# A change to a kernel

A Trainium2 kernel in Tile for eight cores. Each change is traced through the code before it is run; then its result is given, and at the end why.

## The inputs

From the reference program:

~~~python
kernel_name = 'mk_decoder_preln_d1_seqx_r8_8033e1'
~~~

The reference program's inputs, by name, type and shape, before any split over the cores:

~~~text
x: bfloat16 [8, 256, 128]
ctx_1024: bfloat16 [8, 1601, 128]
fside_BxS2_0: bfloat16 [8, 1601]
L0_attn_WQ_w: bfloat16 [128, 128]
L0_attn_WQ_b: bfloat16 [128]
L0_attn_WK_w: bfloat16 [128, 128]
L0_attn_WK_b: bfloat16 [128]
L0_attn_WV_w: bfloat16 [128, 128]
L0_attn_WV_b: bfloat16 [128]
L0_attn_Wo_w: bfloat16 [128, 128]
L0_attn_Wo_b: bfloat16 [128]
L0_xattn_wq: bfloat16 [128, 128]
L0_xattn_bq: bfloat16 [128]
L0_xattn_wk: bfloat16 [128, 128]
L0_xattn_bk: bfloat16 [128]
L0_xattn_wv: bfloat16 [128, 128]
L0_xattn_bv: bfloat16 [128]
L0_xattn_wo: bfloat16 [128, 128]
L0_xattn_bo: bfloat16 [128]
L0_ffn_gate_w: bfloat16 [8, 128]
L0_ffn_w_gate: bfloat16 [8, 128, 256]
L0_ffn_w_up: bfloat16 [8, 128, 256]
L0_ffn_w_down: bfloat16 [8, 256, 128]
~~~

## The kernel

This version passes the check below.

~~~python
import numpy as np
import ml_dtypes
from concourse import mybir, bass
BF = mybir.dt.bfloat16
F16 = mybir.dt.float16
F32 = mybir.dt.float32
ENG = mybir.EngineType
ALU = mybir.AluOpType
ACT = mybir.ActivationFunctionType
SCALE = float(1.0 / np.sqrt(8.0))
SHIFT = 24.0
NEG = -60000.0
B8 = ("core_a", "core_b", "hbm")
def input_shard_spec():
    return {
        "x": (B8, None, None),
        "ctx_1024": (B8, None, None),
        "fside_BxS2_0": (B8, None),
    }
def _tables():
    d = np.arange(128)
    j = d % 8
    perm = np.zeros((128, 128), np.float32)
    for e in range(128):
        if e % 8 < 4:
            perm[e + 4, e] = -1.0
        else:
            perm[e - 4, e] = 1.0
    eye = np.eye(128, dtype=np.float32)
    freq = 1.0 / 10000.0 ** (2.0 * np.arange(4) / 8.0)
    ang = freq[j % 4][:, None] * np.arange(256)[None, :]
    rowm = (d // 32)[:, None] == np.arange(4)[None, :]
    f32 = np.concatenate([np.cos(ang), np.sin(ang), rowm], 1).astype(np.float32)
    mask = np.where(d[:, None] > d[None, :], NEG, 0.0)
    hm = ((d // 8) % 4)[:, None, None] == np.arange(4)[None, :, None]
    hm = np.broadcast_to(hm, (128, 4, 128)).reshape(128, 512)
    hind = (d // 8)[:, None] == np.arange(16)[None, :]
    bm = d[:, None] == np.arange(16)[None, :]
    f16 = np.concatenate([eye, perm, mask, hm, hind, bm], 1).astype(np.float16)
    return f32, f16, eye.astype(ml_dtypes.bfloat16)
def kernel(tc, ins, outs):
    nc = tc.nc
    out = outs[0]
    V, S, T, G = nc.vector, nc.scalar, nc.tensor, nc.gpsimd
    t32, t16, tbf = _tables()
    d32 = nc.inline_tensor(t32, name="kt32")
    d16 = nc.inline_tensor(t16, name="kt16")
    dbf = nc.inline_tensor(tbf, name="ktbf")
    with (
        tc.sbuf_pool(name="const", bufs=1) as cp,
        tc.sbuf_pool(name="work", bufs=2) as wp,
        tc.sbuf_pool(name="pp", bufs=6) as pp,
        tc.psum_pool(name="ps", bufs=1) as ps,
    ):
        def big():
            return ps.tile([128, 1024], F32, name="big", tag="big", bufs=3)
        def small():
            return ps.tile([128, 512], F32, name="misc", tag="misc", bufs=1)
        def new_acc():
            return ps.tile([128, 512], F32, name="acc", tag="acc", bufs=1)
        ctxm = tc.manual_schedule(engines={ENG.PE, ENG.Activation, ENG.DVE, ENG.Pool, ENG.SP})
        ctxm.__enter__()
        def load(name, src, shape, eng=None, dt=BF):
            t = cp.tile(shape, dt, name=name)
            (eng or nc.sync).dma_start(out=t[:], in_=src)
            return t
        def row(n):
            return ins[n][:].rearrange("(o p) -> o p", o=1)
        def tl(name, shape, dt=F32):
            return cp.tile(shape, dt, name=name)
        tiny = tl("tiny", [128, 2])
        V.memset(tiny[:], 0.0)
        zt = tl("zt", [128, 512], F16)
        G.memset(zt[:], 0.0)
        nhalf = tl("nhalf", [128, 1])
        G.memset(nhalf[:], -0.5)
        S.activation(tiny[:, 1:2], tiny[:, 0:1], ACT.Exp)
        x_sb = tl("x_sb", [128, 2, 128], BF)
        xin = ins["x"][0].rearrange("(c p) d -> p c d", p=128)
        nc.sync.dma_start(out=x_sb[:, 0, :], in_=xin[:, 0, :])
        tb = tl("tb", [128, t16.shape[1]], F16)
        nc.sync.dma_start(out=tb[:, 0:256], in_=d16[:, 0:256])
        WK = load("WK", ins["L0_attn_WK_w"][:, :], [128, 128])
        WQ = load("WQ", ins["L0_attn_WQ_w"][:, :], [128, 128])
        nc.sync.dma_start(out=x_sb[:, 1, :], in_=xin[:, 1, :])
        vecA = tl("vecA", [2, 128], BF)
        nc.sync.dma_start(out=vecA[0:1, :], in_=row("L0_attn_WQ_b"))
        nc.sync.dma_start(out=vecA[1:2, :], in_=row("L0_attn_WK_b"))
        cs = load("cs", d32[:, :], [128, 516], dt=F32)
        WV = load("WV", ins["L0_attn_WV_w"][:, :], [128, 128])
        nc.sync.dma_start(out=tb[:, 256:], in_=d16[:, 256:])
        ctx = ins["ctx_1024"][0]
        ctxn = tl("ctxn", [128, 13, 128], BF)
        nc.sync.dma_start(out=ctxn[:, 0:12, :], in_=ctx[0:1536, :].rearrange("(p t) d -> p t d", t=12))
        IB = load("IB", dbf[:, :], [128, 128])
        vecB = tl("vecB", [4, 128], BF)
        for i, n in enumerate(["L0_attn_WV_b", "L0_xattn_bk", "L0_xattn_bq", "L0_xattn_bv"]):
            nc.sync.dma_start(out=vecB[i : i + 1, :], in_=row(n))
        Wo = load("Wo", ins["L0_attn_Wo_w"][:, :], [128, 128])
        ro1 = load("ro1", row("L0_attn_Wo_b"), [1, 128])
        wk = load("wk", ins["L0_xattn_wk"][:, :], [128, 128])
        wv = load("wv", ins["L0_xattn_wv"][:, :], [128, 128])
        wq = load("wq", ins["L0_xattn_wq"][:, :], [128, 128])
        wo = load("wo", ins["L0_xattn_wo"][:, :], [128, 128])
        ro2 = load("ro2", row("L0_xattn_bo"), [1, 128])
        nc.sync.dma_start(out=ctxn[0:65, 12, :], in_=ctx[1536:1601, :])
        gw = load("gw", ins["L0_ffn_gate_w"][:, :], [8, 128])
        wg = load("wg", ins["L0_ffn_w_gate"].rearrange("e d f -> d e f"), [128, 8, 256])
        wu = load("wu", ins["L0_ffn_w_up"].rearrange("e d f -> d e f"), [128, 8, 256])
        wd = load("wd", ins["L0_ffn_w_down"].rearrange("e (p t) d -> p e t d", t=2), [128, 8, 2, 128])
        I16, PERM, MASK = tb[:, 0:128], tb[:, 128:256], tb[:, 256:384]
        HM3 = tb[:, 384:896].rearrange("p (i q) -> p i q", i=4)
        HIND, BM = tb[:, 896:912], tb[:, 912:928]
        COS, SIN, ROWM = cs[:, 0:256], cs[:, 256:512], cs[:, 512:516]
        def warm(n, cols=512):
            p = big()
            for _ in range(n):
                T.matmul(out=p[:, 0:cols], lhsT=zt[:, 0:128], rhs=zt[:, 0:cols], start=True, stop=True, skip_group_check=True)
        warm(9)
        wl = tl("wl", [128, 14], BF)
        fs = ins["fside_BxS2_0"]
        G.dma_start(out=wl[:, 0:12], in_=fs[0, 0:1536].rearrange("(p t) -> p t", t=12))
        G.dma_start(out=wl[0:64, 12:13], in_=fs[0, 1536:1600].rearrange("(p o) -> p o", o=1))
        etile = tl("etile", [128, 8])
        G.memset(etile[:], float(np.e))
        vself = tl("vself", [128, 2, 16, 10], F16)
        V.memset(vself[:, :, :, 8:10], 1.0)
        nshift = tl("nshift", [128, 1])
        V.memset(nshift[:], -SHIFT)
        ones = tl("ones", [128, 128], BF)
        V.memset(ones[:], 1.0)
        KP = tl("KP", [128, 2, 128], BF)
        K13 = tl("K13", [128, 128], BF)
        VP = tl("VP", [128, 8, 2, 9], BF)
        def ln_stats(src, tag):
            mv = wp.tile([128, 2], F32, name="mv" + tag, tag="mv", bufs=3)
            st = wp.tile([128, 6], F32, name="st" + tag, tag="st")
            V.bn_stats(out=st[:], in_=src)
            V.bn_aggr(out=mv[:], in_=st[:])
            r = wp.tile([128, 1], F32, name="r" + tag, tag="r", bufs=3)
            V.tensor_scalar(out=r[:], in0=mv[:, 1:2], scalar1=1e-5, scalar2=None, op0=ALU.add)
            r2 = wp.tile([128, 1], F32, name="r2" + tag, tag="r2", bufs=3)
            G.tensor_tensor(out=r2[:], in0=r[:], in1=nhalf[:], op=ALU.pow)
            return mv, r2
        def ln_apply(src, mv, r2, tag):
            xn = wp.tile([128, 128], F16, name="xn" + tag, tag="xn")
            V.tensor_scalar(out=xn[:], in0=src, scalar1=mv[:, 0:1], scalar2=r2[:], op0=ALU.subtract, op1=ALU.mult)
            return xn
        def transpose_to(dst, src, eng=None):
            p = ps.tile([128, 128], F16, name="tp", tag="misc", bufs=1)
            T.transpose(out=p[:], in_=src, identity=I16)
            if eng is S:
                S.copy(out=dst, in_=p[:])
            else:
                V.tensor_copy(out=dst, in_=p[:])
        WT = tl("WT", [128, 640], BF)
        xnT = tl("xnT", [128, 256], F16)
        bqk = tl("bqk", [128, 2], BF)
        colB = tl("colB", [128, 4])
        ln = [None, None]
        ln[0] = ln_stats(x_sb[:, 0, :], "a0")
        wt = big()
        T.matmul(out=wt[:, 0:256], lhsT=WK[:], rhs=tb[:, 0:256], start=True, stop=True)
        T.matmul(out=wt[:, 256:512], lhsT=WQ[:], rhs=tb[:, 0:256], start=True, stop=True)
        S.copy(out=WT[:, 0:512], in_=wt[:, 0:512])
        ln[1] = ln_stats(x_sb[:, 1, :], "a1")
        m = small()
        T.matmul(out=m[:, 0:2], lhsT=vecA[0:2, :], rhs=I16[0:2, 0:2], start=True, stop=True)
        xn = [None, None]
        xn[0] = ln_apply(x_sb[:, 0, :], *ln[0], "a0")
        V.tensor_copy(out=bqk[:], in_=m[:, 0:2])
        prs = [None, None]
        def qkv_T(c):
            transpose_to(xnT[:, c * 128 : (c + 1) * 128], xn[c][:])
        def qkv_bias(c):
            pr = prs[c] = big()
            for i, (mat, b) in enumerate([(I16, 1), (I16, 0), (PERM, 1), (PERM, 0)]):
                o = (i // 2) * 512 + (i % 2) * 128
                T.matmul(out=pr[:, o : o + 128], lhsT=mat, rhs=bqk[:, b : b + 1].to_broadcast([128, 128]), start=i % 2 == 0, stop=False, skip_group_check=True)
        def qkv_proj(c):
            pr = prs[c]
            cc = slice(c * 128, (c + 1) * 128)
            for i, w in enumerate([0, 2, 1, 3]):
                o = (i // 2) * 512 + (i % 2) * 128
                T.matmul(out=pr[:, o : o + 128], lhsT=WT[:, w * 128 : (w + 1) * 128], rhs=xnT[:, cc], start=False, stop=True, skip_group_check=True)
        rope = tl("rope", [128, 2, 2, 128], F16)
        Qc = [tl(f"qc{c}", [128, 4, 128], F16) for c in range(2)]
        def qkv_rope(c):
            cc = slice(c * 128, (c + 1) * 128)
            pr = prs[c]
            ta = wp.tile([128, 2, 128], F32, name="ta")
            tb2 = wp.tile([128, 2, 128], F32, name="tb2")
            cb = COS[:, cc].unsqueeze(1).to_broadcast([128, 2, 128])
            sb = SIN[:, cc].unsqueeze(1).to_broadcast([128, 2, 128])
            V.tensor_tensor(out=ta[:], in0=pr[:, 0:256].rearrange("p (i q) -> p i q", i=2), in1=cb, op=ALU.mult)
            V.tensor_tensor(out=tb2[:], in0=pr[:, 512:768].rearrange("p (i q) -> p i q", i=2), in1=sb, op=ALU.mult)
            V.tensor_tensor(out=rope[:, c], in0=ta[:], in1=tb2[:], op=ALU.add)
            V.tensor_tensor(out=Qc[c][:], in0=rope[:, c, 1, :].unsqueeze(1).to_broadcast([128, 4, 128]), in1=HM3, op=ALU.mult)
        def qkv_v(c):
            vp = small()
            T.matmul(out=vp[:, 0:128], lhsT=xnT[:, c * 128 : (c + 1) * 128], rhs=WT[:, 512:640], start=True, stop=True)
            S.copy(out=vself[:, c, :, 0:8], in_=vp[:, 0:128].rearrange("p (h j) -> p h j", h=16))
        def s_mask(sc):
            for u in range(2):
                T.matmul(out=sc[:, u * 512 : (u + 1) * 512], lhsT=I16, rhs=MASK.unsqueeze(1).to_broadcast([128, 4, 128]), start=True, stop=False)
        def s_scores(sc, c, kt, half):
            for u in range(2):
                r = slice(64 * half + 32 * u, 64 * half + 32 * u + 32)
                T.matmul(out=sc[:, u * 512 : (u + 1) * 512], lhsT=rope[r, kt, 0, :], rhs=Qc[c][r].rearrange("p i q -> p (i q)"), start=kt != c, stop=True)
        def s_exp(sc):
            P = pp.tile([128, 1024], BF, name="P", tag="P")
            S.activation(P[:], sc[:], ACT.Exp, scale=SCALE, bias=nshift[:])
            return P
        def s_av(acc, P, kt, half, first):
            for hh in range(8):
                h = half * 8 + hh
                T.matmul(out=acc[:, h * 10 : h * 10 + 10], lhsT=P[:, hh * 128 : (hh + 1) * 128], rhs=vself[:, kt, h, :], start=first and hh == 0, stop=True, skip_group_check=True)
        xb = tl("xb", [128, 2, 128])
        bo2 = tl("bo2", [128, 128])
        WoT = tl("WoT", [128, 128], BF)
        x1 = tl("x1", [128, 2, 128])
        x2 = tl("x2", [128, 2, 128])
        xb2 = tl("xb2", [128, 2, 128])
        y = tl("y", [128, 2, 128], BF)
        QX = [tl(f"qx{c}", [128, 4, 128], F16) for c in range(2)]
        QU = [tl(f"qu{c}", [128, 128], F16) for c in range(2)]
        okt = tl("okt", [128, 4, 2, 16])
        def fin(acc, w, base, wT, dst, tag, k):
            st = {}
            def f1():
                r = wp.tile([128, 16], F32, name="rc" + tag, tag="rc")
                a3 = acc[:, 0 : 16 * w].rearrange("p (h j) -> p h j", h=16)
                V.reciprocal(out=r[:], in_=a3[:, :, 8])
                at = st["at"] = wp.tile([128, 16, 8], F16, name="at" + tag, tag="at")
                V.tensor_tensor(out=at[:], in0=a3[:, :, 0:8], in1=r[:].unsqueeze(2).to_broadcast([128, 16, 8]), op=ALU.mult)
                st["r"] = r
            def f2():
                st["aT"] = wp.tile([128, 128], F16, name="aT" + tag, tag="aT")
                transpose_to(st["aT"][:], st["at"][:].rearrange("p h j -> p (h j)"))
            def f3():
                o = small()
                T.matmul(out=o[:, 0:128], lhsT=st["aT"][:], rhs=wT, start=True, stop=True)
                V.tensor_tensor(out=dst, in0=base, in1=o[:, 0:128], op=ALU.add)
            return [f1, f2, f3]
        def to_q(c):
            st = {}
            def q1():
                st["ln"] = ln_stats(x1[:, c, :], f"b{c}")
            def q2():
                st["xn"] = ln_apply(x1[:, c, :], *st["ln"], f"b{c}")
            def xb_():
                G.tensor_tensor(out=xb2[:, c, :], in0=x1[:, c, :], in1=bo2[:], op=ALU.add)
            def q3():
                st["xT"] = wp.tile([128, 128], F16, name="x1T", tag="x1T")
                transpose_to(st["xT"][:], st["xn"][:])
            def q4():
                q = small()
                T.matmul(out=q[:, 0:128], lhsT=wq[:], rhs=st["xT"][:], start=True, stop=True)
                V.tensor_scalar(out=QU[c][:], in0=q[:, 0:128], scalar1=colB[:, 2:3], scalar2=None, op0=ALU.add)
                V.tensor_tensor(out=QX[c][:], in0=QU[c][:].unsqueeze(1).to_broadcast([128, 4, 128]), in1=HM3, op=ALU.mult)
            return [q1, q2, q3, q4, xb_]
        ctxT = tl("ctxT", [128, 14, 128], BF)
        KTr = tl("KTr", [128, 14, 128], BF)
        KTM = tl("KTM", [128, 4, 1536], BF)
        VX = tl("VX", [128, 12, 16, 9], BF)
        V13 = tl("V13", [128, 16, 9], BF)
        wf = tl("wf", [128, 14])
        gwT = tl("gwT", [128, 8], BF)
        def kv(b, ev=None):
            cT = ctxT[:, b * 4 : b * 4 + 4, :].rearrange("p t k -> p (t k)")
            kr = KTr[:, b * 4 : b * 4 + 4, :].rearrange("p t k -> p (t k)")
            def k1():
                p = ps.tile([128, 4, 128], BF, name="ctp", tag="misc", bufs=1)
                for t in range(4):
                    T.transpose(out=p[:, t, :], in_=ctxn[:, b * 4 + t, :], identity=IB[:])
                (S.copy if ev is S else V.tensor_copy)(out=ctxT[:, b * 4 : b * 4 + 4, :], in_=p[:])
            def k2():
                p = small()
                T.matmul(out=p[:], lhsT=wk[:], rhs=cT, start=True, stop=True)
                if ev is S:
                    S.activation(kr, p[:], ACT.Identity, bias=colB[:, 1:2])
                else:
                    V.tensor_scalar(out=kr, in0=p[:], scalar1=colB[:, 1:2], scalar2=None, op0=ALU.add)
            def km(g, eng):
                def f():
                    o = KTM[:, g, b * 512 : (b + 1) * 512]
                    if eng is V:
                        V.tensor_scalar(out=o, in0=kr, scalar1=ROWM[:, g : g + 1], scalar2=None, op0=ALU.mult)
                    else:
                        G.tensor_scalar(out=o, in0=kr, scalar1=ROWM[:, g : g + 1], scalar2=1.0, op0=ALU.mult, op1=ALU.mult)
                return f
            def k3():
                p = small()
                for t in range(4):
                    T.matmul(out=p[:, t * 128 : (t + 1) * 128], lhsT=ctxT[:, b * 4 + t, :], rhs=wv[:], start=True, stop=True, skip_group_check=True)
                V.tensor_tensor(
                    out=VX[:, b * 4 : b * 4 + 4, :, 0:8], in0=p[:].rearrange("p (t h j) -> p t h j", t=4, h=16),
                    in1=wf[:, b * 4 : b * 4 + 4].unsqueeze(2).unsqueeze(3).to_broadcast([128, 4, 16, 8]), op=ALU.mult,
                )
            return k1, k2, km, k3
        def kv_tail():
            st = {}
            def t1():
                p = ps.tile([128, 128], BF, name="ctp2", tag="misc", bufs=1)
                T.transpose(out=p[:, 0:65], in_=ctxn[0:65, 12, :], identity=IB[0:65, 0:65])
                V.tensor_copy(out=ctxT[:, 12, :].rearrange("p (s k) -> p s k", s=2), in_=p[:, 0:64].unsqueeze(1).to_broadcast([128, 2, 64]))
                V.tensor_copy(out=ctxT[:, 13, :], in_=p[:, 64:65].to_broadcast([128, 128]))
            def t2():
                p = small()
                T.matmul(out=p[:, 0:65], lhsT=wk[:], rhs=ctxT[:, 12:14, :].rearrange("p t k -> p (t k)")[:, 64:129], start=True, stop=True)
                V.tensor_scalar(out=KTr[:, 12, 0:65], in0=p[:, 0:65], scalar1=colB[:, 1:2], scalar2=None, op0=ALU.add)
                for pr_ in range(2):
                    for s_ in range(2):
                        g = pr_ + 2 * s_
                        G.tensor_copy(out=KP[32 * g : 32 * g + 32, pr_, 64 * s_ : 64 * s_ + 64], in_=KTr[32 * g : 32 * g + 32, 12, 0:64])
                V.tensor_scalar(out=K13[:, 0:16], in0=HIND, scalar1=KTr[:, 12, 64:65], scalar2=None, op0=ALU.mult)
            def t3():
                p = small()
                for t in (12, 13):
                    T.matmul(out=p[:, (t - 12) * 128 : (t - 11) * 128], lhsT=ctxT[:, t, :], rhs=wv[:], start=True, stop=True, skip_group_check=True)
                T.matmul(out=p[:, 256:264], lhsT=gw[:], rhs=I16[0:8, 0:8], start=True, stop=True, skip_group_check=True)
                p3 = p[:, 0:256].rearrange("p (t h j) -> p t h j", t=2, h=16)
                V.tensor_scalar(out=VP[0:64, :, 0, 0:8], in0=p3[0:64, 0, 0:8, :], scalar1=wf[0:64, 12:13], scalar2=None, op0=ALU.mult)
                V.tensor_scalar(out=VP[64:128, :, 1, 0:8], in0=p3[64:128, 0, 8:16, :], scalar1=wf[64:128, 12:13], scalar2=None, op0=ALU.mult)
                V.scalar_tensor_tensor(out=V13[:, :, 0:8], in0=p3[:, 1, :, :], scalar=wf[:, 13:14], in1=BM.unsqueeze(2).to_broadcast([128, 16, 8]), op0=ALU.mult, op1=ALU.mult)
                V.tensor_copy(out=gwT[:], in_=p[:, 256:264])
            return [t1, t2, t3]
        G.dma_start(out=wl[64:128, 12:13], in_=fs[0, 1536:1600].rearrange("(p o) -> p o", o=1))
        G.dma_start(out=wl[:, 13:14], in_=fs[0:1, 1600:1601].to_broadcast([128, 1]))
        G.memset(KP[:], 0.0)
        G.memset(K13[:], 0.0)
        G.memset(VP[:], 0.0)
        qkv_bias(0)
        qkv_T(0)
        T.matmul(out=wt[:, 512:640], lhsT=WV[:], rhs=I16, start=True, stop=True, skip_group_check=True)
        S.copy(out=WT[:, 512:640], in_=wt[:, 512:640])
        qkv_proj(0)
        xn[1] = ln_apply(x_sb[:, 1, :], *ln[1], "a1")
        qkv_rope(0)
        sc0 = [big(), big()]
        s_mask(sc0[0])
        s_mask(sc0[1])
        qkv_T(1)
        for h in range(2):
            s_scores(sc0[h], 0, 0, h)
        qkv_v(0)
        P0 = [s_exp(sc0[h]) for h in range(2)]
        qkv_bias(1)
        qkv_proj(1)
        qkv_rope(1)
        m = small()
        T.matmul(out=m[:, 0:128], lhsT=Wo[:], rhs=I16, start=True, stop=True)
        V.tensor_copy(out=WoT[:], in_=m[:, 0:128])
        m = small()
        T.matmul(out=m[:, 0:4], lhsT=vecB[0:4, :], rhs=I16[0:4, 0:4], start=True, stop=True)
        V.tensor_copy(out=colB[:], in_=m[:, 0:4])
        V.tensor_scalar(out=wf[:], in0=wl[:], scalar1=1e-20, scalar2=None, op0=ALU.add)
        bvr = tl("bvr", [128, 2, 128], BF)
        G.tensor_tensor(out=bvr[:, 0, :], in0=ones[:], in1=colB[:, 0:1].to_broadcast([128, 128]), op=ALU.mult)
        acc = new_acc()
        s1 = [(0, 0), (0, 1), (1, 0), (1, 1)]
        sc1 = [None] * 4
        P1 = [None] * 4
        def sc_emit(i):
            kt, h = s1[i]
            sc1[i] = big()
            if kt == 1:
                s_mask(sc1[i])
            s_scores(sc1[i], 1, kt, h)
        sc_emit(0)
        s_av(acc, P0[0], 0, 0, True)
        m = small()
        T.matmul(out=m[:, 0:128], lhsT=ones[0:1, :], rhs=ro1[:], start=True, stop=False)
        T.matmul(out=m[:, 0:128], lhsT=bvr[:, 0, :], rhs=WoT[:], start=False, stop=True)
        V.tensor_tensor(out=xb[:], in0=x_sb[:], in1=m[:, 0:128].unsqueeze(1).to_broadcast([128, 2, 128]), op=ALU.add)
        sc_emit(1)
        s_av(acc, P0[1], 0, 1, False)
        P1[0] = s_exp(sc1[0])
        f0 = fin(acc, 10, xb[:, 0, :], WoT[:], x1[:, 0, :], "s0", 0)
        f0[0]()
        sc_emit(2)
        f0[1]()
        P1[1] = s_exp(sc1[1])
        f0[2]()
        qkv_v(1)
        kb0 = kv(0, S)
        G.tensor_tensor(out=bvr[:, 1, :], in0=ones[:], in1=colB[:, 3:4].to_broadcast([128, 128]), op=ALU.mult)
        q0 = to_q(0)
        q0[0]()
        m = small()
        T.matmul(out=m[:, 0:128], lhsT=ones[0:1, :], rhs=ro2[:], start=True, stop=False)
        T.matmul(out=m[:, 0:128], lhsT=bvr[:, 1, :], rhs=wo[:], start=False, stop=True)
        S.copy(out=bo2[:], in_=m[:, 0:128])
        kb0[0]()
        P1[2] = s_exp(sc1[2])
        sc_emit(3)
        q0[1]()
        q0[2]()
        kb0[1]()
        P1[3] = s_exp(sc1[3])
        q0[3]()
        kb0[2](0, V)()
        kb0[2](1, V)()
        kb0[2](2, G)()
        kb0[2](3, G)()
        kb0[3]()
        G.tensor_copy(out=VX[:, :, :, 8], in_=wf[:, 0:12].unsqueeze(2).to_broadcast([128, 12, 16]))
        G.tensor_copy(out=VP[0:64, :, 0, 8], in_=wf[0:64, 12:13].to_broadcast([64, 8]))
        G.tensor_copy(out=VP[64:128, :, 1, 8], in_=wf[64:128, 12:13].to_broadcast([64, 8]))
        q0[4]()
        V.tensor_scalar(out=V13[:, :, 8], in0=BM, scalar1=wf[:, 13:14], scalar2=None, op0=ALU.mult)
        acc = new_acc()
        for i, (kt, h) in enumerate(s1):
            s_av(acc, P1[i], kt, h, i == 0)
        f1 = fin(acc, 10, xb[:, 1, :], WoT[:], x1[:, 1, :], "s1", 1)
        f1[0]()
        accs = [None, None]
        a_first = [True, True]
        def grp_scores(c, lhs):
            q = QX[c][:].rearrange("p i q -> p (i q)")
            sc = big()
            for u in range(2):
                T.matmul(out=sc[:, u * 512 : (u + 1) * 512], lhsT=lhs[u], rhs=q, start=True, stop=True)
            return sc
        def item(c, kind, t=0, half=0):
            if kind == "g":
                lhs = [KTM[:, 2 * half + u, t * 128 : (t + 1) * 128] for u in range(2)]
            else:
                lhs = [KP[:, 0, :], KP[:, 1, :]]
            return (c, kind, t, half, lhs)
        def av(it, P):
            c, kind, t, half, _ = it
            if accs[c] is None:
                accs[c] = new_acc()
            acc = accs[c]
            if kind == "g":
                for hh in range(8):
                    h = half * 8 + hh
                    T.matmul(out=acc[:, h * 9 : h * 9 + 9], lhsT=P[:, hh * 128 : (hh + 1) * 128], rhs=VX[:, t, h, :], start=a_first[c], stop=True, skip_group_check=True)
                    a_first[c] = False
            else:
                a4 = acc[:, 0:144].rearrange("p (s h j) -> p h s j", s=2, h=8)
                for h in range(8):
                    T.matmul(out=a4[:, h, :, :], lhsT=P[:, h * 128 : (h + 1) * 128], rhs=VP[:, h, :, :], start=False, stop=True, skip_group_check=True)
        def odd(c):
            def f():
                sc = small()
                T.matmul(out=sc[:, 0:128], lhsT=K13[:], rhs=QU[c][:], start=True, stop=True)
                P = wp.tile([128, 128], BF, name="P13", tag="P13")
                S.activation(P[:], sc[:, 0:128], ACT.Exp, scale=SCALE)
                odd.P = P
            def g():
                T.matmul(out=accs[c][:, 0:144], lhsT=odd.P[:], rhs=V13[:].rearrange("p h j -> p (h j)"), start=False, stop=True, skip_group_check=True)
            return [f, g]
        def ffn_pieces(c, last):
            st = {}
            def prep1():
                st["ln"] = ln_stats(x2[:, c, :], f"c{c}")
            def prep2():
                st["xn"] = ln_apply(x2[:, c, :], *st["ln"], f"c{c}")
            def prep3():
                xT = st["xT"] = wp.tile([128, 128], F16, name="x3T", tag="x3T")
                transpose_to(xT[:], st["xn"][:])
                st["hT"] = wp.tile([128, 16, 128], BF, name="hT", tag="hT")
                st["th"] = {}
                st["gu"] = {}
            def route1():
                p = small()
                T.matmul(out=p[:, 0:8], lhsT=st["xT"][:], rhs=gwT[:], start=True, stop=True)
                lg = st["lg"] = wp.tile([128, 8], F32, name="lg", tag="lg")
                V.tensor_copy(out=lg[:], in_=p[:, 0:8])
                m8 = st["m8"] = wp.tile([128, 8], F32, name="m8", tag="m8")
                V.max(out=m8[:], in_=lg[:])
                z = wp.tile([128, 8], F32, name="z", tag="z")
                V.tensor_scalar(out=z[:], in0=lg[:], scalar1=m8[:, 0:1], scalar2=None, op0=ALU.subtract)
                ex = st["ex"] = wp.tile([128, 8], F32, name="ex", tag="ex")
                G.tensor_tensor(out=ex[:], in0=etile[:], in1=z[:], op=ALU.pow)
            def route2():
                Z = wp.tile([128, 1], F32, name="Z", tag="Z")
                V.reduce_sum(out=Z[:], in_=st["ex"][:], axis=mybir.AxisListType.X)
                cw = st["cw"] = wp.tile([128, 8], F32, name="cw", tag="cw")
                sm = wp.tile([128, 1], F32, name="sm", tag="sm")
                V.scalar_tensor_tensor(out=cw[:], in0=st["lg"][:], scalar=st["m8"][:, 1:2], in1=st["ex"][:], op0=ALU.is_ge, op1=ALU.mult, accum_out=sm[:])
                V.scalar_tensor_tensor(out=sm[:], in0=Z[:], scalar=1e-20, in1=sm[:], op0=ALU.mult, op1=ALU.add)
                rs = wp.tile([128, 1], F32, name="rs", tag="rs")
                V.reciprocal(out=rs[:], in_=sm[:])
                V.tensor_scalar(out=cw[:], in0=cw[:], scalar1=rs[:], scalar2=1.0 if last else 0.5, op0=ALU.mult, op1=ALU.mult)
            def mm(qd):
                def f():
                    gu = st["gu"][qd] = big()
                    for k in range(4):
                        e, fh = (qd * 4 + k) // 2, k % 2
                        T.matmul(out=gu[:, k * 128 : (k + 1) * 128], lhsT=wg[:, e, fh::2], rhs=st["xT"][:], start=True, stop=True, skip_group_check=True)
                    for k in range(4):
                        e, fh = (qd * 4 + k) // 2, k % 2
                        T.matmul(out=gu[:, 512 + k * 128 : 512 + (k + 1) * 128], lhsT=wu[:, e, fh::2], rhs=st["xT"][:], start=True, stop=True, skip_group_check=True)
                return f
            def act(qd):
                def f():
                    th = st["th"][qd] = wp.tile([128, 512], F32, name="th", tag="th", bufs=4)
                    if last:
                        S.activation(th[:], st["gu"][qd][:, 0:512], ACT.Silu)
                    else:
                        S.activation(th[:], st["gu"][qd][:, 0:512], ACT.Tanh, scale=0.5)
                return f
            def mul(qd):
                def f():
                    th, gu = st["th"][qd], st["gu"][qd]
                    if not last:
                        V.scalar_tensor_tensor(out=th[:], in0=th[:], scalar=1.0, in1=gu[:, 0:512], op0=ALU.add, op1=ALU.mult)
                    V.tensor_tensor(out=st["hT"][:, qd * 4 : qd * 4 + 4, :].rearrange("p k q -> p (k q)"), in0=th[:], in1=gu[:, 512:1024], op=ALU.mult)
                return f
            def down(qd):
                def f():
                    yo = ps.tile([128, 512], F32, name="yo", tag=("misc", "acc")[qd % 2 if last else 0], bufs=1)
                    for e2 in range(2):
                        e = qd * 2 + e2
                        for fh in range(2):
                            T.matmul(out=yo[:, e2 * 128 : (e2 + 1) * 128], lhsT=st["hT"][:, e * 2 + fh, :], rhs=wd[:, e, fh, :], start=fh == 0, stop=fh == 1, skip_group_check=True)
                    st["yo", qd] = yo
                return f
            def comb(qd):
                def f():
                    yo = st["yo", qd]
                    for e2 in range(2):
                        e = qd * 2 + e2
                        cur = st.get(("c", e2), x2[:, c, :] if e2 == 0 else None)
                        dst = wp.tile([128, 128], F32, name="ya", tag=f"ya{e2}")[:]
                        if cur is None:
                            V.tensor_scalar(out=dst, in0=yo[:, e2 * 128 : (e2 + 1) * 128], scalar1=st["cw"][:, e : e + 1], scalar2=None, op0=ALU.mult)
                        else:
                            V.scalar_tensor_tensor(out=dst, in0=yo[:, e2 * 128 : (e2 + 1) * 128], scalar=st["cw"][:, e : e + 1], in1=cur, op0=ALU.mult, op1=ALU.add)
                        st["c", e2] = dst
                    if qd == 3:
                        V.tensor_tensor(out=y[:, c, :], in0=st["c", 0], in1=st["c", 1], op=ALU.add)
                return f
            return prep1, prep2, prep3, route1, route2, mm, act, mul, down, comb
        def seq(*fs_):
            def f():
                for g in fs_:
                    g()
            return f
        items = []
        hooks = {}
        for c in range(2):
            base = len(items)
            its = [item(c, "g", t, h) for t in range(12) for h in range(2)]
            its.insert(20, item(c, "p"))
            items += its
            o = odd(c)
            hooks.setdefault(base + 21, []).append(o[0])
            hooks.setdefault(base + 22, []).append(o[1])
        def hook(i, *f):
            hooks.setdefault(i, []).extend(f)
        q1 = to_q(1)
        kb1, kb2 = kv(1), kv(2)
        hook(0, f1[1])
        hook(1, f1[2], q1[0])
        hook(2, kb1[0], q1[1])
        hook(3, kb1[1])
        hook(4, kb1[2](0, V), kb1[2](1, V), kb1[2](2, G), kb1[2](3, G), kb1[3])
        hook(6, q1[2])
        hook(7, q1[3], q1[4])
        hook(9, kb2[0])
        hook(10, kb2[1])
        hook(11, kb2[2](0, V), kb2[2](1, V), kb2[2](2, G), kb2[2](3, G), kb2[3])
        for i, f in enumerate(kv_tail()):
            hook(13 + i, f)
        n = len(items)
        B = n // 2
        prep1, prep2, prep3, route1, route2, mm, act, mul, down, comb = ffn_pieces(0, False)
        def x0fin():
            x0 = fin(accs[0], 9, xb2[:, 0, :], wo[:], x2[:, 0, :], "x0", 2)
            hook(B, x0[1])
            hook(B + 1, x0[2], prep1)
            hook(B + 2, prep2)
            x0[0]()
        hook(B - 1, x0fin)
        hook(B + 3, prep3)
        hook(B + 4, route1)
        hook(B + 5, route2)
        for qd in range(4):
            b = B + 6 + 4 * qd
            hook(b, mm(qd), act(qd))
            hook(b + 1, mul(qd))
            hook(b + 2, down(qd), comb(qd))
        scs = {}
        scs[0] = grp_scores(0, items[0][4])
        scs[1] = grp_scores(0, items[1][4])
        for i in range(n):
            it = items[i]
            P = pp.tile([128, 1024], BF, name="P", tag="P")
            S.activation(P[:], scs.pop(i)[:], ACT.Exp, scale=SCALE)
            if i + 2 < n:
                scs[i + 2] = grp_scores(items[i + 2][0], items[i + 2][4])
            av(it, P)
            for f in hooks.get(i, []):
                f()
        xf = fin(accs[1], 9, xb2[:, 1, :], wo[:], x2[:, 1, :], "x1", 3)
        S.activation(tiny[:, 1:2], tiny[:, 0:1], ACT.Silu)
        for f in xf:
            f()
        prep1, prep2, prep3, route1, route2, mm, act, mul, down, comb = ffn_pieces(1, True)
        prep1()
        prep2()
        prep3()
        mm(0)()
        act(0)()
        route1()
        mm(1)()
        act(1)()
        mul(0)()
        mm(2)()
        act(2)()
        mul(1)()
        down(0)()
        mm(3)()
        act(3)()
        down(1)()
        mul(2)()
        route2()
        comb(0)()
        down(2)()
        mul(3)()
        comb(1)()
        down(3)()
        comb(2)()
        comb(3)()
        ctxm.__exit__(None, None, None)
        every = tl("every", [128, 8, 2, 128], BF)
        with tc.collective(replica_groups=[list(range(8))], shared_outs=[every[:]], sems=1) as cc:
            (recv,) = cc.sems
            cc.remote_dma_broadcast_einops(every[:], y[:], remote_sem=recv, repeat="R p c f -> S p R c f")
            cc.wait_inc(recv, 16, acquire=[every[:]])
        nc.sync.dma_start(out=out[:, :, :].rearrange("r (c p) f -> p r c f", p=128), in_=every[:])
~~~

## The check

Each version is built for the chip and then run in the instruction-level simulator with its race detector on. The run must end, and the outputs must be finite and agree with the reference within bounds. A version can fail by a data race, a semaphore race, a deadlock, NaN or inf, wrong values, a read of memory that it has not written, or a refusal by the build. The simulator fills memory that was never written with NaN and refuses most reads of bytes that still belong to an earlier tile. Tile gives a tile its slot at its first write; tiles of one tag take their slots in the order in which the code first writes them, while other ready work may be reordered; a deadlock over slots is found when the kernel is built. The race detector takes semaphore waits and drains, with what follows from them, as order. Queue order serves between TensorE's matmuls and transposes, except in the row-tile case below; on another engine it does not order a compute instruction's write after an earlier compute instruction's read, whatever the distance. It also counts as data races, when nothing orders them, two engines on one PSUM bank and 32-partition quadrant, reads included; two matmuls from different row tiles of one tiling mode into one bank and quadrant; and two Pool instructions in which different Q7 cores both read or both write the same 16 partitions, the cores being counted from each operand's start partition. A wait on an engine's compute instruction covers its earlier compute instructions. Most reads of SBUF or PSUM bytes last written under another tensor's name are refused, padding included.

## Change 1, to the kernel above

~~~diff
--- before.py
+++ after.py
@@ -80,27 +80,27 @@
         nc.sync.dma_start(out=x_sb[:, 0, :], in_=xin[:, 0, :])
         tb = tl("tb", [128, t16.shape[1]], F16)
         nc.sync.dma_start(out=tb[:, 0:256], in_=d16[:, 0:256])
+        vecA = tl("vecA", [2, 128], BF)
+        G.dma_start(out=vecA[0:1, :], in_=row("L0_attn_WQ_b"))
+        G.dma_start(out=vecA[1:2, :], in_=row("L0_attn_WK_b"))
         WK = load("WK", ins["L0_attn_WK_w"][:, :], [128, 128])
         WQ = load("WQ", ins["L0_attn_WQ_w"][:, :], [128, 128])
+        cs = load("cs", d32[:, :], [128, 516], dt=F32)
         nc.sync.dma_start(out=x_sb[:, 1, :], in_=xin[:, 1, :])
-        vecA = tl("vecA", [2, 128], BF)
-        nc.sync.dma_start(out=vecA[0:1, :], in_=row("L0_attn_WQ_b"))
-        nc.sync.dma_start(out=vecA[1:2, :], in_=row("L0_attn_WK_b"))
-        cs = load("cs", d32[:, :], [128, 516], dt=F32)
+        nc.sync.dma_start(out=tb[:, 256:], in_=d16[:, 256:])
         WV = load("WV", ins["L0_attn_WV_w"][:, :], [128, 128])
-        nc.sync.dma_start(out=tb[:, 256:], in_=d16[:, 256:])
         ctx = ins["ctx_1024"][0]
         ctxn = tl("ctxn", [128, 13, 128], BF)
         nc.sync.dma_start(out=ctxn[:, 0:12, :], in_=ctx[0:1536, :].rearrange("(p t) d -> p t d", t=12))
         IB = load("IB", dbf[:, :], [128, 128])
+        wk = load("wk", ins["L0_xattn_wk"][:, :], [128, 128])
         vecB = tl("vecB", [4, 128], BF)
         for i, n in enumerate(["L0_attn_WV_b", "L0_xattn_bk", "L0_xattn_bq", "L0_xattn_bv"]):
             nc.sync.dma_start(out=vecB[i : i + 1, :], in_=row(n))
         Wo = load("Wo", ins["L0_attn_Wo_w"][:, :], [128, 128])
         ro1 = load("ro1", row("L0_attn_Wo_b"), [1, 128])
-        wk = load("wk", ins["L0_xattn_wk"][:, :], [128, 128])
+        wq = load("wq", ins["L0_xattn_wq"][:, :], [128, 128])
         wv = load("wv", ins["L0_xattn_wv"][:, :], [128, 128])
-        wq = load("wq", ins["L0_xattn_wq"][:, :], [128, 128])
         wo = load("wo", ins["L0_xattn_wo"][:, :], [128, 128])
         ro2 = load("ro2", row("L0_xattn_bo"), [1, 128])
         nc.sync.dma_start(out=ctxn[0:65, 12, :], in_=ctx[1536:1601, :])
@@ -116,7 +116,7 @@
             p = big()
             for _ in range(n):
                 T.matmul(out=p[:, 0:cols], lhsT=zt[:, 0:128], rhs=zt[:, 0:cols], start=True, stop=True, skip_group_check=True)
-        warm(9)
+        warm(5)
         wl = tl("wl", [128, 14], BF)
         fs = ins["fside_BxS2_0"]
         G.dma_start(out=wl[:, 0:12], in_=fs[0, 0:1536].rearrange("(p t) -> p t", t=12))
@@ -137,10 +137,9 @@
             st = wp.tile([128, 6], F32, name="st" + tag, tag="st")
             V.bn_stats(out=st[:], in_=src)
             V.bn_aggr(out=mv[:], in_=st[:])
-            r = wp.tile([128, 1], F32, name="r" + tag, tag="r", bufs=3)
-            V.tensor_scalar(out=r[:], in0=mv[:, 1:2], scalar1=1e-5, scalar2=None, op0=ALU.add)
             r2 = wp.tile([128, 1], F32, name="r2" + tag, tag="r2", bufs=3)
-            G.tensor_tensor(out=r2[:], in0=r[:], in1=nhalf[:], op=ALU.pow)
+            V.tensor_scalar(out=mv[:, 1:2], in0=mv[:, 1:2], scalar1=1e-5, scalar2=None, op0=ALU.add)
+            G.tensor_tensor(out=r2[:], in0=mv[:, 1:2], in1=nhalf[:], op=ALU.pow)
             return mv, r2
         def ln_apply(src, mv, r2, tag):
             xn = wp.tile([128, 128], F16, name="xn" + tag, tag="xn")
@@ -163,7 +162,6 @@
         T.matmul(out=wt[:, 0:256], lhsT=WK[:], rhs=tb[:, 0:256], start=True, stop=True)
         T.matmul(out=wt[:, 256:512], lhsT=WQ[:], rhs=tb[:, 0:256], start=True, stop=True)
         S.copy(out=WT[:, 0:512], in_=wt[:, 0:512])
-        ln[1] = ln_stats(x_sb[:, 1, :], "a1")
         m = small()
         T.matmul(out=m[:, 0:2], lhsT=vecA[0:2, :], rhs=I16[0:2, 0:2], start=True, stop=True)
         xn = [None, None]
@@ -330,31 +328,30 @@
         G.memset(KP[:], 0.0)
         G.memset(K13[:], 0.0)
         G.memset(VP[:], 0.0)
+        qkv_T(0)
         qkv_bias(0)
-        qkv_T(0)
-        T.matmul(out=wt[:, 512:640], lhsT=WV[:], rhs=I16, start=True, stop=True, skip_group_check=True)
-        S.copy(out=WT[:, 512:640], in_=wt[:, 512:640])
         qkv_proj(0)
-        xn[1] = ln_apply(x_sb[:, 1, :], *ln[1], "a1")
+        ln[1] = ln_stats(x_sb[:, 1, :], "a1")
         qkv_rope(0)
         sc0 = [big(), big()]
         s_mask(sc0[0])
         s_mask(sc0[1])
-        qkv_T(1)
+        T.matmul(out=wt[:, 512:640], lhsT=WV[:], rhs=I16, start=True, stop=True, skip_group_check=True)
+        S.copy(out=WT[:, 512:640], in_=wt[:, 512:640])
         for h in range(2):
             s_scores(sc0[h], 0, 0, h)
-        qkv_v(0)
         P0 = [s_exp(sc0[h]) for h in range(2)]
+        xn[1] = ln_apply(x_sb[:, 1, :], *ln[1], "a1")
+        qkv_T(1)
+        vp = small()
+        T.matmul(out=vp[:, 0:128], lhsT=xnT[:, 0:128], rhs=WT[:, 512:640], start=True, stop=True)
+        V.tensor_copy(out=vself[:, 0, :, 0:8], in_=vp[:, 0:128].rearrange("p (h j) -> p h j", h=16))
         qkv_bias(1)
         qkv_proj(1)
         qkv_rope(1)
         m = small()
-        T.matmul(out=m[:, 0:128], lhsT=Wo[:], rhs=I16, start=True, stop=True)
-        V.tensor_copy(out=WoT[:], in_=m[:, 0:128])
-        m = small()
         T.matmul(out=m[:, 0:4], lhsT=vecB[0:4, :], rhs=I16[0:4, 0:4], start=True, stop=True)
         V.tensor_copy(out=colB[:], in_=m[:, 0:4])
-        V.tensor_scalar(out=wf[:], in0=wl[:], scalar1=1e-20, scalar2=None, op0=ALU.add)
         bvr = tl("bvr", [128, 2, 128], BF)
         G.tensor_tensor(out=bvr[:, 0, :], in0=ones[:], in1=colB[:, 0:1].to_broadcast([128, 128]), op=ALU.mult)
         acc = new_acc()
@@ -367,52 +364,60 @@
             if kt == 1:
                 s_mask(sc1[i])
             s_scores(sc1[i], 1, kt, h)
+        kb0 = kv(0)
+        m = small()
+        T.matmul(out=m[:, 0:128], lhsT=Wo[:], rhs=I16, start=True, stop=True)
+        V.tensor_copy(out=WoT[:], in_=m[:, 0:128])
         sc_emit(0)
         s_av(acc, P0[0], 0, 0, True)
+        kb0[0]()
+        sc_emit(1)
+        s_av(acc, P0[1], 0, 1, False)
+        f0 = fin(acc, 10, xb[:, 0, :], WoT[:], x1[:, 0, :], "s0", 0)
+        f0[0]()
+        P1[0] = s_exp(sc1[0])
+        P1[1] = s_exp(sc1[1])
         m = small()
         T.matmul(out=m[:, 0:128], lhsT=ones[0:1, :], rhs=ro1[:], start=True, stop=False)
         T.matmul(out=m[:, 0:128], lhsT=bvr[:, 0, :], rhs=WoT[:], start=False, stop=True)
         V.tensor_tensor(out=xb[:], in0=x_sb[:], in1=m[:, 0:128].unsqueeze(1).to_broadcast([128, 2, 128]), op=ALU.add)
-        sc_emit(1)
-        s_av(acc, P0[1], 0, 1, False)
-        P1[0] = s_exp(sc1[0])
-        f0 = fin(acc, 10, xb[:, 0, :], WoT[:], x1[:, 0, :], "s0", 0)
-        f0[0]()
+        f0[1]()
         sc_emit(2)
-        f0[1]()
-        P1[1] = s_exp(sc1[1])
         f0[2]()
-        qkv_v(1)
-        kb0 = kv(0, S)
-        G.tensor_tensor(out=bvr[:, 1, :], in0=ones[:], in1=colB[:, 3:4].to_broadcast([128, 128]), op=ALU.mult)
         q0 = to_q(0)
         q0[0]()
-        m = small()
-        T.matmul(out=m[:, 0:128], lhsT=ones[0:1, :], rhs=ro2[:], start=True, stop=False)
-        T.matmul(out=m[:, 0:128], lhsT=bvr[:, 1, :], rhs=wo[:], start=False, stop=True)
-        S.copy(out=bo2[:], in_=m[:, 0:128])
-        kb0[0]()
         P1[2] = s_exp(sc1[2])
         sc_emit(3)
+        kb0[1]()
         q0[1]()
+        P1[3] = s_exp(sc1[3])
         q0[2]()
-        kb0[1]()
-        P1[3] = s_exp(sc1[3])
-        q0[3]()
         kb0[2](0, V)()
-        kb0[2](1, V)()
         kb0[2](2, G)()
         kb0[2](3, G)()
+        kb0[2](1, V)()
+        q0[3]()
+        V.tensor_scalar(out=wf[:], in0=wl[:], scalar1=1e-20, scalar2=None, op0=ALU.add)
         kb0[3]()
-        G.tensor_copy(out=VX[:, :, :, 8], in_=wf[:, 0:12].unsqueeze(2).to_broadcast([128, 12, 16]))
-        G.tensor_copy(out=VP[0:64, :, 0, 8], in_=wf[0:64, 12:13].to_broadcast([64, 8]))
-        G.tensor_copy(out=VP[64:128, :, 1, 8], in_=wf[64:128, 12:13].to_broadcast([64, 8]))
-        q0[4]()
-        V.tensor_scalar(out=V13[:, :, 8], in0=BM, scalar1=wf[:, 13:14], scalar2=None, op0=ALU.mult)
         acc = new_acc()
         for i, (kt, h) in enumerate(s1):
+            if i == 2:
+                qkv_v(1)
             s_av(acc, P1[i], kt, h, i == 0)
         f1 = fin(acc, 10, xb[:, 1, :], WoT[:], x1[:, 1, :], "s1", 1)
+        def prep_late():
+            G.tensor_copy(out=VX[:, :, :, 8], in_=wf[:, 0:12].unsqueeze(2).to_broadcast([128, 12, 16]))
+            G.tensor_tensor(out=bvr[:, 1, :], in0=ones[:], in1=colB[:, 3:4].to_broadcast([128, 128]), op=ALU.mult)
+        def bo2_():
+            m = small()
+            T.matmul(out=m[:, 0:128], lhsT=ones[0:1, :], rhs=ro2[:], start=True, stop=False)
+            T.matmul(out=m[:, 0:128], lhsT=bvr[:, 1, :], rhs=wo[:], start=False, stop=True)
+            V.tensor_copy(out=bo2[:], in_=m[:, 0:128])
+            q0[4]()
+            G.tensor_copy(out=VP[0:64, :, 0, 8], in_=wf[0:64, 12:13].to_broadcast([64, 8]))
+            G.tensor_copy(out=VP[64:128, :, 1, 8], in_=wf[64:128, 12:13].to_broadcast([64, 8]))
+            V.tensor_scalar(out=V13[:, :, 8], in0=BM, scalar1=wf[:, 13:14], scalar2=None, op0=ALU.mult)
+        prep_late()
         f1[0]()
         accs = [None, None]
         a_first = [True, True]
@@ -474,7 +479,10 @@
                 z = wp.tile([128, 8], F32, name="z", tag="z")
                 V.tensor_scalar(out=z[:], in0=lg[:], scalar1=m8[:, 0:1], scalar2=None, op0=ALU.subtract)
                 ex = st["ex"] = wp.tile([128, 8], F32, name="ex", tag="ex")
-                G.tensor_tensor(out=ex[:], in0=etile[:], in1=z[:], op=ALU.pow)
+                if last:
+                    G.tensor_tensor(out=ex[:], in0=etile[:], in1=z[:], op=ALU.pow)
+                else:
+                    S.activation(ex[:], z[:], ACT.Exp)
             def route2():
                 Z = wp.tile([128, 1], F32, name="Z", tag="Z")
                 V.reduce_sum(out=Z[:], in_=st["ex"][:], axis=mybir.AxisListType.X)
@@ -485,30 +493,47 @@
                 rs = wp.tile([128, 1], F32, name="rs", tag="rs")
                 V.reciprocal(out=rs[:], in_=sm[:])
                 V.tensor_scalar(out=cw[:], in0=cw[:], scalar1=rs[:], scalar2=1.0 if last else 0.5, op0=ALU.mult, op1=ALU.mult)
-            def mm(qd):
-                def f():
-                    gu = st["gu"][qd] = big()
+            def mm2(p):
+                def f():
+                    gu = st["gu"][p] = small()
+                    for part, w in enumerate((wg, wu)):
+                        for fh in range(2):
+                            o = part * 256 + fh * 128
+                            T.matmul(out=gu[:, o : o + 128], lhsT=w[:, p, fh::2], rhs=st["xT"][:], start=True, stop=True, skip_group_check=True)
+                return f
+            def act2(p):
+                def f():
+                    th = st["th"][p] = wp.tile([128, 256], F32, name="th2", tag="th2", bufs=2)
+                    S.activation(th[:], st["gu"][p][:, 0:256], ACT.Tanh, scale=0.5)
+                return f
+            def mul2(p):
+                def f():
+                    th, gu = st["th"][p], st["gu"][p]
+                    V.scalar_tensor_tensor(out=th[:], in0=th[:], scalar=1.0, in1=gu[:, 0:256], op0=ALU.add, op1=ALU.mult)
+                    V.tensor_tensor(out=st["hT"][:, p * 2 : p * 2 + 2, :].rearrange("p k q -> p (k q)"), in0=th[:], in1=gu[:, 256:512], op=ALU.mult)
+                return f
+            def gmm(qd, part):
+                def f():
+                    t_ = st.get(("b", qd // 2, part))
+                    if t_ is None:
+                        t_ = st["b", qd // 2, part] = big()
+                    w = (wg, wu)[part]
                     for k in range(4):
                         e, fh = (qd * 4 + k) // 2, k % 2
-                        T.matmul(out=gu[:, k * 128 : (k + 1) * 128], lhsT=wg[:, e, fh::2], rhs=st["xT"][:], start=True, stop=True, skip_group_check=True)
-                    for k in range(4):
-                        e, fh = (qd * 4 + k) // 2, k % 2
-                        T.matmul(out=gu[:, 512 + k * 128 : 512 + (k + 1) * 128], lhsT=wu[:, e, fh::2], rhs=st["xT"][:], start=True, stop=True, skip_group_check=True)
+                        o = (qd % 2) * 512 + k * 128
+                        T.matmul(out=t_[:, o : o + 128], lhsT=w[:, e, fh::2], rhs=st["xT"][:], start=True, stop=True, skip_group_check=True)
                 return f
             def act(qd):
                 def f():
                     th = st["th"][qd] = wp.tile([128, 512], F32, name="th", tag="th", bufs=4)
-                    if last:
-                        S.activation(th[:], st["gu"][qd][:, 0:512], ACT.Silu)
-                    else:
-                        S.activation(th[:], st["gu"][qd][:, 0:512], ACT.Tanh, scale=0.5)
+                    S.activation(th[:], st["b", qd // 2, 0][:, (qd % 2) * 512 : (qd % 2) * 512 + 512], ACT.Silu)
                 return f
             def mul(qd):
                 def f():
-                    th, gu = st["th"][qd], st["gu"][qd]
-                    if not last:
-                        V.scalar_tensor_tensor(out=th[:], in0=th[:], scalar=1.0, in1=gu[:, 0:512], op0=ALU.add, op1=ALU.mult)
-                    V.tensor_tensor(out=st["hT"][:, qd * 4 : qd * 4 + 4, :].rearrange("p k q -> p (k q)"), in0=th[:], in1=gu[:, 512:1024], op=ALU.mult)
+                    V.tensor_tensor(
+                        out=st["hT"][:, qd * 4 : qd * 4 + 4, :].rearrange("p k q -> p (k q)"), in0=st["th"][qd][:],
+                        in1=st["b", qd // 2, 1][:, (qd % 2) * 512 : (qd % 2) * 512 + 512], op=ALU.mult,
+                    )
                 return f
             def down(qd):
                 def f():
@@ -534,7 +559,7 @@
                     if qd == 3:
                         V.tensor_tensor(out=y[:, c, :], in0=st["c", 0], in1=st["c", 1], op=ALU.add)
                 return f
-            return prep1, prep2, prep3, route1, route2, mm, act, mul, down, comb
+            return dict(prep1=prep1, prep2=prep2, prep3=prep3, route1=route1, route2=route2, mm2=mm2, act2=act2, mul2=mul2, gmm=gmm, act=act, mul=mul, down=down, comb=comb)
         def seq(*fs_):
             def f():
                 for g in fs_:
@@ -548,8 +573,9 @@
             its.insert(20, item(c, "p"))
             items += its
             o = odd(c)
-            hooks.setdefault(base + 21, []).append(o[0])
-            hooks.setdefault(base + 22, []).append(o[1])
+            at_ = base + (21, 2)[c]
+            hooks.setdefault(at_, []).append(o[0])
+            hooks.setdefault(at_ + 1, []).append(o[1])
         def hook(i, *f):
             hooks.setdefault(i, []).extend(f)
         q1 = to_q(1)
@@ -557,33 +583,43 @@
         hook(0, f1[1])
         hook(1, f1[2], q1[0])
         hook(2, kb1[0], q1[1])
-        hook(3, kb1[1])
-        hook(4, kb1[2](0, V), kb1[2](1, V), kb1[2](2, G), kb1[2](3, G), kb1[3])
-        hook(6, q1[2])
-        hook(7, q1[3], q1[4])
+        hook(3, kb1[1], kb1[2](0, V), kb1[2](1, V), kb1[2](2, G), kb1[2](3, G))
+        hook(4, kb1[3])
+        hook(5, q1[2])
+        hook(6, q1[3])
+        hook(7, bo2_, q1[4])
         hook(9, kb2[0])
-        hook(10, kb2[1])
-        hook(11, kb2[2](0, V), kb2[2](1, V), kb2[2](2, G), kb2[2](3, G), kb2[3])
+        hook(10, kb2[1], kb2[2](0, V), kb2[2](1, V), kb2[2](2, G), kb2[2](3, G))
+        hook(11, kb2[3])
         for i, f in enumerate(kv_tail()):
             hook(13 + i, f)
         n = len(items)
         B = n // 2
-        prep1, prep2, prep3, route1, route2, mm, act, mul, down, comb = ffn_pieces(0, False)
+        F0 = ffn_pieces(0, False)
         def x0fin():
             x0 = fin(accs[0], 9, xb2[:, 0, :], wo[:], x2[:, 0, :], "x0", 2)
             hook(B, x0[1])
-            hook(B + 1, x0[2], prep1)
-            hook(B + 2, prep2)
+            hook(B + 1, x0[2], F0["prep1"])
+            hook(B + 2, F0["prep2"])
             x0[0]()
         hook(B - 1, x0fin)
-        hook(B + 3, prep3)
-        hook(B + 4, route1)
-        hook(B + 5, route2)
+        hook(B + 3, F0["prep3"])
+        hook(B + 4, F0["route1"])
+        late = []
+        b = B + 5
         for qd in range(4):
-            b = B + 6 + 4 * qd
-            hook(b, mm(qd), act(qd))
-            hook(b + 1, mul(qd))
-            hook(b + 2, down(qd), comb(qd))
+            for pp_ in range(2):
+                p = 2 * qd + pp_
+                hook(b, F0["mm2"](p))
+                hook(b + 1, F0["act2"](p), F0["mul2"](p))
+                b += 2
+            if qd == 0:
+                hook(b, F0["route2"])
+            if b < n - 1:
+                hook(b, F0["down"](qd), F0["comb"](qd))
+                b += 1
+            else:
+                late.append(qd)
         scs = {}
         scs[0] = grp_scores(0, items[0][4])
         scs[1] = grp_scores(0, items[1][4])
@@ -598,30 +634,43 @@
                 f()
         xf = fin(accs[1], 9, xb2[:, 1, :], wo[:], x2[:, 1, :], "x1", 3)
         S.activation(tiny[:, 1:2], tiny[:, 0:1], ACT.Silu)
-        for f in xf:
-            f()
-        prep1, prep2, prep3, route1, route2, mm, act, mul, down, comb = ffn_pieces(1, True)
-        prep1()
-        prep2()
-        prep3()
-        mm(0)()
+        F1 = ffn_pieces(1, True)
+        xf[0]()
+        for qd in late:
+            F0["down"](qd)()
+        xf[1]()
+        warm(6, 128)
+        xf[2]()
+        warm(24, 128)
+        F1["prep1"]()
+        for qd in late:
+            F0["comb"](qd)()
+        F1["prep2"]()
+        F1["prep3"]()
+        warm(6, 128)
+        gmm, act, mul, down, comb = (F1[k] for k in ("gmm", "act", "mul", "down", "comb"))
+        gmm(0, 0)()
+        F1["route1"]()
         act(0)()
-        route1()
-        mm(1)()
+        gmm(1, 0)()
         act(1)()
+        gmm(0, 1)()
         mul(0)()
-        mm(2)()
+        gmm(1, 1)()
+        mul(1)()
+        gmm(2, 0)()
         act(2)()
-        mul(1)()
+        gmm(3, 0)()
+        act(3)()
         down(0)()
-        mm(3)()
-        act(3)()
+        gmm(2, 1)()
+        mul(2)()
+        gmm(3, 1)()
         down(1)()
-        mul(2)()
-        route2()
+        F1["route2"]()
+        mul(3)()
         comb(0)()
         down(2)()
-        mul(3)()
         comb(1)()
         down(3)()
         comb(2)()
~~~

### Trace

1. Diff in order.
- Loads: `vecA` moves to the Pool DMA queue; `cs`, `tb[:, 256:]`, `wk`, `wq` move within SP.
- `warm(9)` becomes `warm(5)`.
- `ln_stats`: tag `r` is dropped and `mv[:, 1:2]` is updated in place.
- `ln[1]`, `xn[1]`, the `wt[:, 512:640]` matmul and its copy, and `qkv_T(1)` move; the chunk-0 value copy goes to VectorE (tags `big`, `misc`).
- `WoT`, `wf`, `kb0`, `xb`, `f0` and `qkv_v(1)` move; `prep_late` and `bo2_` are new (tags `misc`, `acc`, `big`).
- `route1`: `ex` comes from ScalarE for chunk 0.
- FFN: `mm2`, `act2`, `mul2` use `misc` and a new tag `th2`; `gmm` uses `big`.
- Hooks: odd key of chunk 1 at base+2; FFN 0 packed from B+5; a list `late`.
- Tail: `late` pieces, extra `warm` calls, F1 reordered.

2. Loads. The DMAs into `vecA[0:1]` and `vecA[1:2]` precede the matmul that reads `vecA[0:2, :]`, under the same name. Both sides are BF, so no cast occurs. `tb[:, 0:256]` and `tb[:, 256:]` still cover all columns. Tile generates the semaphores, so this closes.

3. `ln_stats`. VectorE adds 1e-5 into `mv[:, 1:2]`, and Pool reads it as the base of `pow`. `ln_apply` uses only `mv[:, 0:1]` and `r2`. The variance column is not needed again; both operands are SBUF. Closed.

4. Early `big` tiles, three buffers. First writes are the warm tile, `wt`, `prs[0]`, `sc0[0]`, `sc0[1]`. Warm has no later user, so `sc0[0]` has a place. Does `sc0[1]` need `wt`, whose last matmul now stands after `s_mask(sc0[1])`? `prs[0]` has its last reader in `qkv_rope(0)`, before the masks, and needs nothing from them. With slots taken from a free pool, `sc0[1]` can take that one. A strict rotation would instead hand it the slot of `wt`; the printed lines do not force that. `prs[1]` then follows `wt`, released by the copy into `WT[:, 512:640]`.

5. Chunk-0 middle. `vself[:, 0]` is written before `s_av(acc, P0[0], ...)`; `WoT` and `bvr[:, 0]` before the `xb` sum; `xb` before `f0[2]`. `wf` is written before `kb0[3]`, its first reader. In the `s1` loop, i=0 and 1 read `vself[:, 0]`, and `qkv_v(1)` runs at i=2, ahead of kt=1. Each `misc` tile here has its reader written before the next `misc` write: transpose then copy, matmul then copy. Closed.

6. `bo2_` at hook 7 writes `bo2`, then runs `q0[4]`, and `q1[4]` follows. `x1[:, 1]` came at hook 1. `VP` column 8 is written at hook 7 and read by item 20; `V13` column 8 is read at hook 22. `VX` column 8 is written by `prep_late` before item 0. All reads find written bytes.

7. `items` holds 24+1 per chunk, so n=50 and B=25. Odd of chunk 1 runs at 27 and 28; `accs[1]` is first written at item 25, so the accumulate at 28 finds an existing tile. `x0fin` at 24 reads `accs[0]` before the new `acc` write at 25. Closed.

8. FFN 0 hooks. b=30: `mm2(0)` at 30, `act2`/`mul2` at 31, p=1 at 32 and 33, then `route2`, `down(0)`, `comb(0)` at 34. qd=1 ends at 39, qd=2 at 44. For qd=3: p=6 at 45/46, p=7 at 47/48, then b=49, and `b < n - 1` is 49 < 49, false. So `late = [3]`. Within the loop each `gu` is read by `mul2` before the next `misc` write, and `hT` index p*2+fh matches `down`.

9. Which tag does the late `down(3)` use? `tag=("misc", "acc")[qd % 2 if last else 0]` with `last` false gives index 0, so `misc`, `bufs=1`. Its reader is `comb(3)`, on VectorE.

10. The tail by engine, in the written order:
- TensorE: `F0["down"](3)` writes `yo` in `misc`; `xf[1]` transposes into `tp`, also `misc`; then `warm(6, 128)` and `xf[2]`'s matmul into `misc`.
- VectorE: `xf[0]` (reciprocal, multiply); `xf[1]`'s `tensor_copy` of `tp`; `xf[2]`'s add into `x2`; `prep1`; only then `F0["comb"](3)`, the reader of `yo`.

11. Can `tp` obtain the slot? The only `misc` slot belongs to `yo` until `comb(3)` has read it. `comb(3)` stands on VectorE behind the copy of `tp`, and that copy needs the transpose, which needs the slot. The cycle is transpose → slot of `yo` → `comb(3)` → VectorE order → copy of `tp` → transpose.

12. Could `comb(3)` move ahead? The block is under `tc.manual_schedule(engines={..., ENG.DVE, ...})`, still open until `ctxm.__exit__`, which names both engines; the written order therefore is their order. The Trainium skill describes the VectorE queue as strict FIFO, so the chip would not reorder it either. The first-write order also keeps `yo` before `tp`. No line releases `yo` sooner.

13. Remaining tail. F1's `down(0)` in `misc` and `down(1)` in `acc` have `comb(0)` before `down(2)` and `comb(1)` before `down(3)`. F1's four `big` tiles: the third, for `gmm(2, 0)`, needs one of three after the warm tile; `gmm(2, 1)` follows `mul(0)` and `mul(1)`, which free both first-pair tiles. These close.

14. Weighing. No race, wrong value or unwritten read was found; the early `big` order is safe under a free pool. The slot cycle over `misc` at the late `down(3)` exists on every schedule that keeps the written VectorE order, and it concerns slots, so the build should report it. Forecast: deadlock.

Verdict before the run: it deadlocks (chance of passing: 7 in 100).

### Result

The version deadlocked.

~~~text
concourse.bass_interp.DeadlockException: Deadlock detected!
Tile tp_1345 (needed by I-1346, InstMatmult from kernel.py::150) is waiting for a slot of tag 'misc' of pool 'ps' (bufs=1); all of that tag's slots are held by yo_1339.
If the tiles on a line above must be live at the same time, raise bufs= for their tag or give some of them another tag.
Core 0, ins I-1347, InstTensorCopy from kernel.py::154 deadlocked waiting for instruction I-1346, InstMatmult from kernel.py::150 to complete in instruction I-1347
Core 0, ins I-1349, InstMatmult from kernel.py::118 deadlocked waiting for instruction I-1346, InstMatmult from kernel.py::150 to start in instruction I-1349
Core 0, ins I-1350, InstMatmult from kernel.py::118 deadlocked waiting for instruction I-1349, InstMatmult from kernel.py::118 to start in instruction I-1350
Core 0, ins I-1351, InstMatmult from kernel.py::118 deadlocked waiting for instruction I-1350, InstMatmult from kernel.py::118 to start in instruction I-1351
Core 0, ins I-1356, InstMatmult from kernel.py::240 deadlocked waiting for instruction I-1347, InstTensorCopy from kernel.py::154 to complete in instruction I-1356
Core 0, ins I-1356, InstMatmult from kernel.py::240 deadlocked waiting for instruction I-1354, InstMatmult from kernel.py::118 to start in instruction I-1356
Core 0, ins I-1356, InstMatmult from kernel.py::240 deadlocked waiting for instruction I-1346, InstMatmult from /opt
~~~

## Trying a fix

Step 11 found this fault: `tp_1345` is the transpose tile of `xf[1]`, `yo_1339` the late `down(3)` tile in `misc`, and I-1347 the VectorE copy ahead of `comb(3)`. The late `yo` needs another slot; `acc` is free after `xf[0]`. The message is cut.

~~~diff
--- before.py
+++ after.py
@@ -538,5 +538,5 @@
             def down(qd):
                 def f():
-                    yo = ps.tile([128, 512], F32, name="yo", tag=("misc", "acc")[qd % 2 if last else 0], bufs=1)
+                    yo = ps.tile([128, 512], F32, name="yo", tag=("misc", "acc")[qd % 2 if last else qd // 3], bufs=1)
                     for e2 in range(2):
                         e = qd * 2 + e2
~~~

For chunk 0 only `qd` 3, the sole entry of `late`, moves to `acc`. `xf[0]` has both last reads of `accs[1]` before it, and `comb(3)` reads it before F1's `down(1)` takes that slot. The `misc` slot is then free for `tp`. No PSUM is added. What remains is a second fault in the reordered tail, or wrong values or a race, that the deadlock hid; a recount of the tail's tags found none. Chance of passing: 86 in 100.

The patched version passed the check.

The run confirms that moving the late `yo` to `acc` removes the slot cycle and that the rest of the tail passes; the patched version was not run on a chip. The patch cures the fault. It gives up an overlap: the matmuls of `down(3)` now wait for both reads of `accs[1]` in `xf[0]`. Keeping `misc` and writing the `late` loop of `down` after `xf[2]()` is another place, not tested.

## Why change 1 failed

The deciding rule combines the code, which lists VectorE in `manual_schedule`, with Tile's slot rule: tiles of one tag are first written in the order of the code, and a slot returns only after every access to its tile. In the kernel before the change, `hook(b + 2, down(qd), comb(qd))` kept writer and reader together, with no other `misc` write between them.

On a chip. The build stops while the instructions are being ordered, so no program exists and nothing reaches a chip.

The trace in hindsight. One clause of step 13 is inexact: the gate tile of the first pair is read only by `act(0)` and `act(1)`, which free it, while `mul(0)` and `mul(1)` free the up tile. All four are written before `gmm(2, 1)`, so the step's conclusion stands. Steps 8 to 12 decided the case, and they hold.

Step 4 rests on slots coming from a free pool and not in strict rotation. The patched version keeps that early `big` order and passes, so the order is not blocked. The trace named no second fault, and the run of the patched version showed none.

To carry over. When a change moves a tile's reader away from its writer, list every write to the same tag between them, and check with the tag's `bufs` whether an in-order engine must finish work on a waiting tile before it reaches the reader that frees the slot.
